# Fourier-domain gating with residual, then two-scale reduced attention, per image

A Trainium2 kernel in raw Bass, and a series of changes to it. Each change is traced through the code, then its result is given.

The host code builds one instruction list per engine with `Queue`: each counted `do` adds 1 to that engine's semaphore and returns a token, each `dma` adds 16 to its own semaphore, and a token passed to a later call becomes a `wait_ge` unless that queue has already waited for as high a count. Per image, PE matmuls take `Z` through a DFT, ACT, DVE and Pool form and apply `GATE` to `RE` and `IM`, and the inverse is added to `Z` as `XF`. PE transposes turn `XF` into `XFT`, from which two strided convolutions with `TAP1` and `TAP2` make the reduced keys and values, while `stage` makes split bf16 queries that SP copies into `QS`. The attention loop takes maxima, exponentials, weighted sums and a projection added into `Z`. Buffers such as `R1`, `R2`, `R4`, `R6` and `W` and the eight PSUM banks are reused between phases, so the tokens and the order within each engine's queue separate one use from the next.

## The inputs

The reference program's inputs, by name, type and shape:

~~~text
x: float32 [16, 64, 128, 128]
L0_conv_lpf: float32 [7]
L1_conv_fg_w1: float32 [16, 64]
L1_conv_fg_w2: float32 [64, 16]
L1_conv_q_w: float32 [64, 64]
L1_conv_q_b: float32 [64]
L1_conv_sr1_w: float32 [64, 64, 8, 8]
L1_conv_sr1_b: float32 [64]
L1_conv_ln1_g: float32 [64]
L1_conv_ln1_b: float32 [64]
L1_conv_kv1_w: float32 [64, 128]
L1_conv_kv1_b: float32 [128]
L1_conv_sr2_w: float32 [64, 64, 16, 16]
L1_conv_sr2_b: float32 [64]
L1_conv_ln2_g: float32 [64]
L1_conv_ln2_b: float32 [64]
L1_conv_kv2_w: float32 [64, 128]
L1_conv_kv2_b: float32 [128]
L1_conv_dw_w: float32 [64, 1, 3, 3]
L1_conv_proj_w: float32 [64, 64]
L1_conv_proj_b: float32 [64]
~~~

## The kernel

This version passes the check below. Parts that the changes do not touch are left out, as marked.

~~~python
from contextlib import ExitStack
import numpy as np
import concourse.bass as bass
from concourse import mybir
F32 = mybir.dt.float32
BF16 = mybir.dt.bfloat16
ALU = mybir.AluOpType
ACT = mybir.ActivationFunctionType
AX = mybir.AxisListType
B, C, S = 16, 64, 128
NPIX = S * S
HALF = NPIX // 2
RANK = NPIX // 2
KH = 65
CK = 87
STEPS = 26
AHEAD = 2
NP = 4
CUTS = [HALF * i // NP for i in range(NP + 1)]
MIDS = [a + int(0.4375 * (b - a)) for a, b in zip(CUTS, CUTS[1:])]
SIGNED = sum(b - m for m, b in zip(MIDS, CUTS[1:]))
REMW = np.array([61, 62, 63, 64, 65, 66, 125, 126, 127])
REMY = np.array([128, 129, 130, 131, 132, 256, 257, 258, 259, 260])
BIG = 1.0e30
SMALL = {}
_off = 0
for _n, _w in (("ident", 128), ("pair", 128), ("ones64", 64), ("cdft", 128), ("sdft", 128), ("nsdft", 128),
               ("fdft", 128), ("edft", 128), ("phalf", 128),
               ("ut", 261), ("dt", 384), ("d0", 64), ("d1", 64), ("ur", 80), ("w1", 32), ("w2", 128), ("qw", 128), ("qb", 1),
               ("sr1b", 1), ("sr2b", 1), ("ln1g", 1), ("ln1b", 1), ("ln2g", 1), ("ln2b", 1),
               ("kv1w", 128), ("kv2w", 128), ("k1b", 1), ("v1b", 1), ("k2b", 1), ("v2b", 1),
               ("dw", 9), ("pw", 128)):
    SMALL[_n] = (_off, _w)
    _off += _w
NSMALL = _off
class Queue:
    def __init__(self, sem):
        self.sem, self.count, self.ops, self.seen = sem, 0, [], {}
    def wait(self, *tokens):
        for t in tokens:
            if t is not None and self.seen.get(t[0], 0) < t[1]:
                self.seen[t[0]] = t[1]
                self.ops.append(lambda e, t=t: e.wait_ge(t[0], t[1]))
    def do(self, fn, *tokens, inc=True):
        self.wait(*tokens)
        if not inc:
            self.ops.append(fn)
            return None
        self.count += 1
        self.ops.append(lambda e: fn(e).then_inc(self.sem, 1))
        return (self.sem, self.count)
    def dma(self, sem, n, out, in_, *tokens):
        self.wait(*tokens)
        self.ops.append(lambda e: e.dma_start(out, in_).then_inc(sem, 16))
        return (sem, 16 * n)
    def run(self, e):
        for op in self.ops:
            op(e)
def program(nc, x, lev, msel, xh, small, sr1w, sr2w, restw, out, nb=B):
    ctx = ExitStack()
    with ctx:
        def sb(name, shape, dt=F32):
            return ctx.enter_context(nc.sbuf_tensor(name, shape, dt))
        def sem(name):
            return ctx.enter_context(nc.semaphore(name))
# ... lines 66 to 70 left out
        Z = sb("Z", [128, C, S])
        R4 = sb("R4", [128, 8448])
        W = sb("Wk", [128, 3072])
# ... lines 74 to 78 left out
        KST = sb("KST", [104, 4, 320], BF16)
        identb = sb("identb", [128, 128], BF16)
        ps = ctx.enter_context(nc.psum_tensor("ps", [128, 8, 512], F32))
        def c(name, rows=128):
            o, w = SMALL[name]
            return cst[0:rows, o:o + w]
        xc = R6[:, :]
        junk = R5[:, 0:1024].bitcast(BF16)
# ... lines 87 to 89 left out
        XH = R2[:, 0:C * S].rearrange("p (c w) -> p c w", c=C)
        RE = R1[:, 0:C * KH].rearrange("p (c k) -> p c k", c=C)
        IM = R1[:, C * KH:2 * C * KH].rearrange("p (c k) -> p c k", c=C)
        MAG = R4[:, 0:66 * C].rearrange("p (k c) -> p k c", c=C)
        GATE = R4[:, 66 * C:132 * C].rearrange("p (k c) -> p k c", c=C)
        MAGT = R2[:, 0:33 * 128]
        HID = R2[0:32, 33 * 128:66 * 128]
        XF = R2[:, 0:S * C].rearrange("p (w c) -> p w c", c=C)
        XFT = R4[:, 0:64 * S].rearrange("p (v h) -> p v h", h=S)
        PB = R1[:, :].rearrange("p (b k n) -> p b k n", b=2, k=10)
        T1 = [W[:, 261 * i:261 * i + 261] for i in range(2)]
        Y = [W[:, 522 + 522 * i:1044 + 522 * i].rearrange("p (j n) -> p j n", j=2) for i in range(2)]
        VT = [W[:, 1566 + 261 * i:1827 + 261 * i] for i in range(2)]
        YR = [W[0:80, 2088 + 261 * i:2349 + 261 * i] for i in range(2)]
        T1R = W[0:72, 2610:2871]
        dr = R4[0:80, 7296:8320].rearrange("p (k n) -> p k n", k=8)
        XR = [W[:, 2872 + 72 * i:2944 + 72 * i].rearrange("p (g w) -> p g w", g=8) for i in range(2)]
        V = [R4[0:CK, 4224 + 1536 * i:5760 + 1536 * i].rearrange("p (i g n) -> p i g n", i=3, g=4) for i in range(2)]
        S1 = [W[:, 512 * i:512 * i + 512].rearrange("p (g k) -> p g k", g=4) for i in range(2)]
        SQR = [W[:, 1024 + 260 * i:1284 + 260 * i].rearrange("p (g k) -> p g k", g=4) for i in range(2)]
        SQI = [W[:, 1544 + 260 * i:1804 + 260 * i].rearrange("p (g k) -> p g k", g=4) for i in range(2)]
        A1 = [W[:, 512 * i:512 * i + 512].rearrange("p (g k) -> p g k", g=4) for i in range(2)]
        A2 = [W[:, 1024 + 512 * i:1536 + 512 * i].rearrange("p (g k) -> p g k", g=4) for i in range(2)]
        RR = [W[:, 2048 + 512 * i:2560 + 512 * i] for i in range(2)]
        XS, XQ, XN, KK = (R2[0:64, 320 * i:320 * i + 320] for i in range(4))
        VS = R2[0:64, 1280:1664]
        KS = R2[0:64, 1664:2144].bitcast(BF16).rearrange("p (l k) -> p l k", l=3)
        VX = R2[:, 2944:3328].rearrange("p (b k) -> p b k", b=12)
        XP = R2[:, 2944:3264]
        VP1 = R2[0:64, 2144:2468].rearrange("p (a b) -> p a b", a=18)
        VP2 = R2[0:64, 2468:2568].rearrange("p (a b) -> p a b", a=10)
        QL = R2[:, 3328:4352].bitcast(BF16)
        TAP1 = R1[:, 0:2048].rearrange("p (t o) -> p t o", o=64)
        TAP2 = R1[:, 2048:10240].rearrange("p (t o) -> p t o", o=64)
        QH = R5[:, 0:1024].bitcast(BF16)
        QM = R5[:, 1024:2048].bitcast(BF16)
        QS = [R6[0:104, 4096 * i:4096 * i + 4096].bitcast(BF16)
              .rearrange("p (h n) -> p h n", h=4) for i in range(2)]
        QS.append(R2[0:104, 4352:8448].bitcast(BF16).rearrange("p (h n) -> p h n", h=4))
        MX = [R2[:, 2576 + 16 * i:2592 + 16 * i].rearrange("p (a b) -> p a b", a=4) for i in range(2)]
        M8 = [R2[:, 2608 + 16 * i:2624 + 16 * i].bitcast(BF16).rearrange("p (a b c) -> p a b c", a=4, c=2)
              for i in range(2)]
        RD = [R2[:, 2640 + 16 * i:2656 + 16 * i].rearrange("p (a b) -> p a b", a=4) for i in range(2)]
        RX = [R2[:, 512 * i:512 * i + 512] for i in range(2)]
        MR = [W[0:8, 2560 + 256 * i:2816 + 256 * i].bitcast(BF16) for i in range(2)]
        OR = [W[:, 512 * i:512 * i + 512] for i in range(2)]
        ON = W[:, 1024:1536]
        RS = [W[:, 1536 + 512 * i:2048 + 512 * i] for i in range(2)]
# ... lines 138 to 144 left out
        def queues():
            return [Queue(x) for x in sems] + [Queue(None)]
        def load_next(sp, it, *after):
            xr = x[bass.ds(it, 1), :, :].rearrange("a c (t n) -> (a t) c n", t=2)
            for t in range(2):
                tok = sp.dma(s_xc, t + 1, xc[64 * t:64 * t + 64, :], xr[t, :, :], *after)
            return tok
# ... lines 152 to 227 left out
        def loop(it):
# ... lines 229 to 247 left out
            def slot(n=1):
                for _ in range(n):
                    next(med, None)
            def rest_in(r):
                k = r % 2
                for w0, w1, o in ((61, 67, 0), (125, 128, 6)):
                    tX[r] = pool.do(lambda e, w0=w0, w1=w1, o=o: e.tensor_copy(
                        XR[k][:, :, o:o + w1 - w0], XH[:, 8 * r:8 * r + 8, w0:w1]), add[r], tR.get(r - 2))
            def rest_up(r):
                p = pe.do(lambda e: e.matmul(ps[0:72, 7, 0:261], lhsT=XR[r % 2].rearrange("p g w -> p (g w)"), rhs=ut,
                                             start=True, stop=True), tX[r], bk7[0])
                bk7[0] = tR[r] = dve.do(lambda e: e.tensor_copy(T1R, ps[0:72, 7, 0:261]), p, tR.get(r - 1))
            def rest_up2(r):
                p = pe.do(lambda e: e.matmul(ps[0:80, 7, 0:261], lhsT=c("ur", 72), rhs=T1R, start=True, stop=True),
                          tR[r], bk7[0])
                bk7[0] = tR[r] = act.do(lambda e: e.activation(YR[r % 2], ps[0:80, 7, 0:261], ACT.Relu, scale=4.0),
                                        p, freeYR[r % 2])
            for n in range(C + 6):
# ... lines 266 to 297 left out
                if 0 <= m < C and m % 4 == 3:
                    gq, vb = m // 4, (m // 4) % 2
                    for i in range(3):
                        p = pe.do(lambda e, i=i, vb=vb: e.matmul(ps[:, 6, :], lhsT=dt[:, i, :], rhs=V[vb][:, i, :, :],
                                                                 start=i == 0, stop=i == 2), tV[m], fD, inc=i == 2)
                    freeV[vb] = p
                    tZ[gq] = fD = dve.do(lambda e, gq=gq: e.tensor_copy(
                        Z[:, 4 * gq:4 * gq + 4, :], ps[:, 6, :].rearrange("p (g w) -> p g w", g=4)), p, (s_out, 16))
                m = n - 2
                if 0 <= m < C:
                    k, r = m % 2, m // 8
                    for j in range(2):
                        o = slice(64 * j, 64 * j + 64)
                        pe.do(lambda e, k=k, j=j, o=o: e.matmul(ps[o, 3 + k, 0:261], lhsT=c(f"d{j}"), rhs=Y[k][:, j, :],
                                                                start=True, stop=False), tB[m], tR[r], t_dr, fC[k], inc=False)
                    for j in range(2):
                        o = slice(64 * j, 64 * j + 64)
                        p = pe.do(lambda e, k=k, m=m, r=r, o=o: e.matmul(ps[o, 3 + k, 0:261], lhsT=dr[:, m % 8, o], rhs=YR[r % 2],
                                                                         start=False, stop=True), inc=j == 1)
                    freeY[k] = p
                    if m % 8 == 7:
# ... lines 319 to 328 left out
            for n in range(17):
                slot(1)
                if n < 16:
                    k = n % 2
                    for i in range(4):
                        p = pe.do(lambda e, n=n, i=i, k=k: e.matmul(
                            ps[:, k, 128 * i:128 * i + 128], lhsT=Z[:, 4 * n + i, :], rhs=c("fdft"),
                            start=True, stop=True), tZ[n], f1[k], inc=i == 3)
                    tS[n] = f1[k] = dve.do(lambda e, k=k: e.tensor_copy(
                        S1[k], ps[:, k, :].rearrange("p (g k) -> p g k", g=4)), p, freeS[k], freeT[0], freeT[1], freeY[0], freeY[1], freeVT[0], freeVT[1])
                m = n - 1
                if m >= 0:
# ... lines 341 to 343 left out
                    pe.do(lambda e, k=k, pr=pr: e.matmul(pr, lhsT=c("cdft"), rhs=S1[k][:, :, 0:65],
                                                         start=True, stop=False), tS[m], fr[k], fi[k], inc=False)
                    p1 = pe.do(lambda e, k=k, pr=pr: e.matmul(pr[:, :, 1:64], lhsT=c("sdft"), rhs=S1[k][:, :, 65:128],
                                                              start=False, stop=True))
                    pe.do(lambda e, k=k, pi=pi: e.matmul(pi, lhsT=c("nsdft"), rhs=S1[k][:, :, 0:65],
                                                         start=True, stop=False), inc=False)
                    p2 = pe.do(lambda e, k=k, pi=pi: e.matmul(pi[:, :, 1:64], lhsT=c("cdft"), rhs=S1[k][:, :, 65:128],
                                                              start=False, stop=True))
                    freeS[k] = p2
                    act.do(lambda e, m=m, pr=pr: e.activation(RE[:, 4 * m:4 * m + 4, :], pr, ACT.Copy), p1)
                    a = fr[k] = act.do(lambda e, k=k, pr=pr: e.activation(SQR[k], pr, ACT.Square), freeQ[k], freeY[0], freeY[1], freeVT[0], freeVT[1])
                    tR[m] = a
                    b = fi[k] = dve.do(lambda e, m=m, pi=pi: e.tensor_copy(IM[:, 4 * m:4 * m + 4, :], pi), p2)
                    tI[m] = b
                    q1 = pool.do(lambda e, m=m, k=k: e.tensor_tensor(SQI[k], IM[:, 4 * m:4 * m + 4, :],
# ... lines 359 to 364 left out
            tT = []
            for grp in range(9):
                k = grp % 2
                np_ = 4 if grp < 8 else 1
                for i in range(np_):
                    p = pe.do(lambda e, grp=grp, i=i, k=k: e.transpose(
                        ps[:, 5 + k, 128 * i:128 * i + 128],
                        MAG[:, 2 * (4 * grp + i):2 * (4 * grp + i) + 2, :].rearrange("p k c -> p (k c)"),
                        c("ident")), tq, mz, bk[k], inc=i == np_ - 1)
                bk[k] = dve.do(lambda e, grp=grp, np_=np_, k=k: e.tensor_copy(
                    MAGT[:, 512 * grp:512 * grp + 128 * np_], ps[:, 5 + k, 0:128 * np_]), p, add[7], freeT[0], freeT[1], tX[7])
                tT.append(bk[k])
            lT = bk
            bk = [f1[0], f1[1]]
            tH = []
            for grp in range(9):
                k, w = grp % 2, 512 if grp < 8 else 128
                p = pe.do(lambda e, grp=grp, k=k, w=w: e.matmul(ps[0:32, k, 0:w], lhsT=c("w1"),
                                                                rhs=MAGT[:, 512 * grp:512 * grp + w],
                                                                start=True, stop=True), tT[grp], bk[k])
                bk[k] = act.do(lambda e, grp=grp, k=k, w=w: e.activation(HID[:, 512 * grp:512 * grp + w],
                                                                         ps[0:32, k, 0:w], ACT.Gelu), p)
                tH.append(bk[k])
                slot(1)
            lH = bk
            bk = [fr[0], fr[1]]
            tG = None
            for grp in range(9):
                k, np_ = grp % 2, 4 if grp < 8 else 1
                for i in range(np_):
                    pp = 4 * grp + i
                    p = pe.do(lambda e, pp=pp, i=i, k=k: e.matmul(
                        ps[:, 2 + k, 128 * i:128 * i + 128], lhsT=HID[:, 128 * pp:128 * pp + 128], rhs=c("w2", 32),
                        start=True, stop=True), tH[grp], bk[k], inc=i == np_ - 1)
                tG = bk[k] = act.do(lambda e, grp=grp, np_=np_, k=k: e.activation(
                    GATE[:, 8 * grp:8 * grp + 2 * np_, :].rearrange("p k c -> p (k c)"),
                    ps[:, 2 + k, 0:128 * np_], ACT.Sigmoid), p)
            lG = bk
            bI = [lH[0], lH[1]]
            bJ = [lG[0], lG[1]]
            freeA, freeR = [p, p], [p, p]
            tP, tX, tRR = {}, {}, {}
            gt = GATE.rearrange("p k c -> p c k")
            for n in range(18):
                if n < 16:
                    k, s4 = n % 2, slice(4 * n, 4 * n + 4)
                    a1 = dve.do(lambda e, k=k, s4=s4: e.tensor_tensor(A1[k][:, :, 0:65], RE[:, s4, :],
                                                                      gt[:, s4, 0:65], ALU.mult), tG, freeA[k], tR[n], tM)
                    a2 = dve.do(lambda e, k=k, s4=s4: e.scalar_tensor_tensor(
                        A2[k][:, :, 0:65], IM[:, s4, :], -1.0, gt[:, s4, 0:65], ALU.mult, ALU.mult), tI[n])
                    a3 = pool.do(lambda e, k=k, s4=s4: e.tensor_tensor(A1[k][:, :, 65:128], IM[:, s4, 1:64],
                                                                       gt[:, s4, 1:64], ALU.mult), tG, freeA[k], tI[n])
                    a4 = pool.do(lambda e, k=k, s4=s4: e.tensor_tensor(A2[k][:, :, 65:128], RE[:, s4, 1:64],
                                                                       gt[:, s4, 1:64], ALU.mult), tR[n])
                    tP[n] = (a1, a2, a3, a4)
                m = n - 1
                if 0 <= m < 16:
                    k = m % 2
                    for i in range(4):
                        o = ps[:, k, 128 * i:128 * i + 128]
                        pe.do(lambda e, o=o, i=i, k=k: e.matmul(o, lhsT=A1[k][:, i, :], rhs=c("cdft"),
                                                                start=True, stop=False), *tP[m], bI[k], inc=False)
                        p = pe.do(lambda e, o=o, i=i, k=k: e.matmul(o, lhsT=A2[k][:, i, :], rhs=c("sdft"),
                                                                    start=False, stop=True), inc=i == 3)
                    freeA[k] = p
                    tRR[m] = bI[k] = act.do(lambda e, k=k: e.activation(RR[k], ps[:, k, :], ACT.Copy), p, freeR[k])
                m = n - 2
                if 0 <= m:
                    k = m % 2
                    p = pe.do(lambda e, k=k: e.matmul(ps[:, 2 + k, :], lhsT=c("edft"), rhs=RR[k],
                                                      start=True, stop=True), tRR[m], bJ[k])
                    freeR[k] = p
                    slot(1)
                    tX[m] = bJ[k] = dve.do(lambda e, m=m, k=k: e.tensor_tensor(
                        XF[:, :, 4 * m:4 * m + 4].rearrange("p w g -> p g w"),
                        ps[:, 2 + k, :].rearrange("p (g w) -> p g w", g=4), Z[:, 4 * m:4 * m + 4, :], ALU.add), p)
            lJ, lI = bJ, bI
            t_w1 = sp.dma(s_w1, 1, TAP1[:, :, :], sr1w, a1, a2, a3, a4)
            t_w2 = [sp.dma(s_w2[i], 1, TAP2[:, 43 * i:min(43 * i + 43, 128), :], sr2w[:, 43 * i:min(43 * i + 43, 128), :])
                    for i in range(3)]
            for _ in med:
                pass
            bk = [lT[1], done[0]]
            tF = []
            pT = []
            for grp in range(16):
                k = grp % 2
                for i in range(4):
                    v = 4 * grp + i
                    p = pe.do(lambda e, v=v, i=i, k=k: e.transpose(
                        ps[:, 6 + k, 128 * i:128 * i + 128], XF[:, 2 * v:2 * v + 2, :].rearrange("p w c -> p (w c)"),
                        c("ident")), tX[15], bk[k], inc=i == 3)
                o = XFT[:, 4 * grp:4 * grp + 4, :]
                src = ps[:, 6 + k, :].rearrange("p (v h) -> p v h", h=S)
                if k:
                    bk[k] = act.do(lambda e, o=o, src=src: e.activation(o, src, ACT.Copy), p, a2, a4, tX[15])
                else:
                    bk[k] = dve.do(lambda e, o=o, src=src: e.tensor_copy(o, src), p, a2, a4, tX[15])
                tF.append(bk[k])
            lF = bk
            NU = 8
            b6, b7 = lF[0], lF[1]
            tL, tN, tE, tQm, tU, tMD, tR1, tM8 = {}, {}, {}, {}, {}, {}, {}, {}
            freeU, freeP, freeOR, freeRS, freeMX, freeM8, freeON, freeRD = {}, [None] * 2, [None] * 2, [None] * 2, \
                [None] * 2, [None] * 2, None, [None] * 2
            oo, _ = SMALL["qw"]
            def stage(g, j):
                nonlocal b6
                v0, o = 16 * g + 4 * j, 512 * j
                p = pe.do(lambda e: e.matmul(ps[:, 6, :], lhsT=c("qw"), rhs=XFT[:, v0:v0 + 4, :], start=True, stop=True),
                          b6, lF[0], lF[1])
                gone = [tL[u][0] for u in (2 * g - 2, 2 * g - 1) if u >= 0]
                a = act.do(lambda e: e.activation(QH[:, o:o + 512], ps[:, 6, :], ACT.Identity, bias=c("qb")),
                           p, p1, *gone)
                r = RS[j % 2]
                a = b6 = dve.do(lambda e: e.scalar_tensor_tensor(r, ps[:, 6, :], c("qb"), QH[:, o:o + 512],
                                                                 ALU.add, ALU.subtract), a, freeRS[j % 2])
                a = pool.do(lambda e: e.tensor_copy(QM[:, o:o + 512], r), a, *gone)
                freeRS[j % 2] = pool.do(lambda e: e.tensor_tensor(QL[:, o:o + 512], r, QM[:, o:o + 512], ALU.subtract), a)
                tQm[g] = freeRS[j % 2]
            def load_unit(u, a=0, b=24):
                g, par, k = u // 2, u % 2, u % 3
                for n in range(a, b):
                    r, h = n // 4, n % 4
                    r0 = 64 * par + 16 * h
                    t_ = sp.dma(s_qs[k], 24 * (u // 3) + n + 1, QS[k][16 * r:16 * r + 16, h, :],
                                (QH, QH, QH, QM, QM, QL)[r][r0:r0 + 16, :], tQm[g], freeU.get(u - 3))
                tL[u] = (t_,)
            def maxima(u, s4, i):
                t = 4 * u + s4
                k, h0, blk_, bq = t % 2, 2 * (i % 2), i // 2, i % 2
                for r in range(2):
                    q = QS[u % 3][0:96, h0 + r, 512 * s4 + 128 * blk_:512 * s4 + 128 * blk_ + 128]
                    p = pe.do(lambda e, q=q, r=r: e.matmul(ps[:, 2 + 2 * bq + r, 0:320], lhsT=q, rhs=KST[0:96, h0 + r, :],
                                                           start=True, stop=True),
                              tL[u][0], tK, bM[bq], inc=r == 1)
                bM[bq] = dve.do(lambda e: e.tensor_reduce(MX[k][:, blk_, h0:h0 + 2],
                                                          ps[:, 2 + 2 * bq:4 + 2 * bq, 0:320], axis=AX.X, op=ALU.max), p)
            def split_max(u, s4):
                t = 4 * u + s4
                k = t % 2
                a = dve.do(lambda e: e.tensor_copy(M8[k][:, :, :, 0], MX[k]), *bM, freeM8[k])
                tM8[t] = dve.do(lambda e: e.tensor_tensor(M8[k][:, :, :, 1], MX[k], M8[k][:, :, :, 0], ALU.subtract), a)
            def lay_max(u, s4):
# ... lines 509 to 512 left out
                for i in range(4):
                    p = pe.do(lambda e, i=i: e.transpose(pb[0:8, 128 * i:128 * i + 128],
                                                         M8[k][:, i, :, :].rearrange("p a b -> p (a b)"), identb[:, :]),
                              a, b6, inc=i == 3)
                freeM8[k] = p
                a = b6 = act.do(lambda e: e.activation(MR[k], pb[0:8, :], ACT.Copy), p, tN.get(t - 2))
                n = 4 * (t // 2)
                for h in range(4):
                    n += 1
                    tN[t] = sp.dma(s_m[k], n, QS[u % 3][96:104, h, 512 * s4:512 * s4 + 512], MR[k], a, freeU.get(u - 3))
            def scores(t, w):
                u, s4, k, g2 = t // 4, t % 4, t % 2, w % 2
                if w < 8:
                    h, c0 = w // 2, 128 * (w % 2)
                    p = pe.do(lambda e: e.matmul(ps[:, g2, :], lhsT=KST[:, h, c0:c0 + 128],
                                                 rhs=QS[u % 3][:, h, 512 * s4:512 * s4 + 512], start=True, stop=True),
                              tN[t], tL[u][0], bS[g2])
                else:
                    for r in range(2):
                        h = 2 * (w - 8) + r
                        p = pe.do(lambda e, h=h, r=r: e.matmul(
                            ps[64 * r:64 * r + 64, g2, :], lhsT=KST[:, h, 256:320],
                            rhs=QS[u % 3][:, h, 512 * s4:512 * s4 + 512], start=True, stop=True), bS[g2], inc=r == 1)
                if w == 9:
                    freeU[u] = p
                tE[t] = bS[g2] = act.do(lambda e: e.activation(PB[:, k, w, :], ps[:, g2, :], ACT.Exp),
                                        p, freeP[k])
            def weigh(t, i):
                nonlocal b7
                k = t % 2
                for h in range(4):
                    src = 2 * h + i if i < 2 else 8 + h // 2
                    p = pe.do(lambda e, h=h, src=src: e.matmul(
                        ps[32 * h:32 * h + 32, 7, :], lhsT=VX[:, 4 * i + h, :], rhs=PB[:, k, src, :],
                        start=i == 0, stop=i == 2), tE[t], b7, tV, inc=i == 2 and h == 3)
                if i == 2:
                    freeP[k] = p
                    tU[t] = b7 = act.do(lambda e: e.activation(OR[k], ps[:, 7, :], ACT.Copy), p, freeOR[k])
            def denominators(t):
                nonlocal b6
                k = t % 2
                for i in range(4):
                    p = pe.do(lambda e, i=i: e.transpose(ps[:, 6, 128 * i:128 * i + 128], OR[k][:, 128 * i:128 * i + 128],
                                                         c("ident")), tU[t], b6, inc=i == 3)
                b6 = dve.do(lambda e: e.reciprocal(
                    RD[k], ps[:, 6, :].rearrange("p (a h d) -> p a h d", a=4, h=4)[:, :, :, 16]), p, tR1.get(t - 2))
                tR1[t] = pool.do(lambda e: e.tensor_copy(
                    RX[k].rearrange("p (a h d) -> p a h d", a=4, h=4), RD[k].unsqueeze(3).to_broadcast([128, 4, 4, 32])),
                    b6, freeRD[k], tK)
            def normalise(t):
                nonlocal b6
                k = t % 2
                for i in range(4):
                    p = pe.do(lambda e, i=i: e.transpose(ps[:, 6, 128 * i:128 * i + 128], RX[k][:, 128 * i:128 * i + 128],
                                                         c("ident")), tR1[t], b6, inc=i == 3)
                freeRD[k] = p
                freeOR[k] = tMD[t] = b6 = dve.do(lambda e: e.tensor_tensor(ON, OR[k], ps[:, 6, :], ALU.mult), p, freeON)
            def project_out(t):
                nonlocal b6, freeON
                u, s4 = t // 4, t % 4
                w0 = 2 * (16 * (u // 2) + 4 * s4) + u % 2
                for i in range(4):
                    p = pe.do(lambda e, i=i: e.matmul(ps[:, 6, 128 * i:128 * i + 128], lhsT=ON[:, 128 * i:128 * i + 128],
                                                      rhs=c("pw"), start=True, stop=True), tMD[t], b6, inc=i == 3)
                freeON = p
                zz = Z[:, :, w0:w0 + 7:2].rearrange("p c w -> p w c")
                b6 = dve.do(lambda e: e.tensor_tensor(
                    zz, ps[:, 6, :].rearrange("p (w c) -> p w c", w=4)[:, :, 0:64], zz, ALU.add), p)
                return b6
            for j in range(4):
                stage(0, j)
            load_unit(0)
            for n in range(32):
                i, j, r = n // 4, n % 4, 64 * (n % 2)
                p1 = pe.do(lambda e, n=n, i=i, j=j, r=r: e.matmul(
                    ps[r:r + 64, 0, 0:256].rearrange("p (a b) -> p a b", a=16), lhsT=TAP1[:, n, :],
                    rhs=XFT[:, j::4, i::8], start=n < 2, stop=n >= 30), *lF, lI[0], t_w1, inc=n == 31)
            for n in range(128):
                i, j, r = n // 8, n % 8, 64 * (n % 2)
                p2 = pe.do(lambda e, n=n, i=i, j=j, r=r: e.matmul(
                    ps[r:r + 64, 1, 0:64].rearrange("p (a b) -> p a b", a=8), lhsT=TAP2[:, n, :],
                    rhs=XFT[:, j::8, i::16], start=n < 2, stop=n >= 126), lI[1], t_w2[n // 43], inc=n == 127)
            vz = dve.do(lambda e: e.memset(R2[0:64, 2144:2568], 0.0), *lF)
            a1 = act.do(lambda e: e.activation(XP[:, 0:256], ps[:, 0, 0:256], ACT.Copy), p1, *lF)
            a = dve.do(lambda e: e.tensor_copy(XP[:, 256:320], ps[:, 1, 0:64]), p2)
            p = pe.do(lambda e: e.matmul(ps[0:64, 2, 0:320], lhsT=c("pair")[:, 0:64], rhs=XP, start=True, stop=True),
                      a, a1, lJ[0])
            dve.do(lambda e: e.tensor_scalar(XS[:, 0:256], ps[0:64, 2, 0:256], c("sr1b", 64), None, ALU.add), p)
            a = dve.do(lambda e: e.tensor_scalar(XS[:, 256:320], ps[0:64, 2, 256:320], c("sr2b", 64), None, ALU.add))
            p = pe.do(lambda e: e.matmul(ps[0:64, 0, 0:320], lhsT=c("ones64", 64), rhs=XS[:, :], start=True, stop=True), a)
            a = dve.do(lambda e: e.tensor_tensor(XS[:, :], XS[:, :], ps[0:64, 0, 0:320], ALU.subtract), p)
            a = dve.do(lambda e: e.tensor_tensor(XQ[:, :], XS[:, :], XS[:, :], ALU.mult), a)
            p = pe.do(lambda e: e.matmul(ps[0:64, 1, 0:320], lhsT=c("ones64", 64), rhs=XQ[:, :], start=True, stop=True), a)
            a = dve.do(lambda e: e.tensor_scalar(XQ[:, :], ps[0:64, 1, 0:320], 1e-5, None, ALU.add), p)
            a = act.do(lambda e: e.activation(XQ[:, :], XQ[:, :], ACT.Sqrt), a)
            a = dve.do(lambda e: e.reciprocal(XQ[:, :], XQ[:, :]), a)
            a = dve.do(lambda e: e.tensor_tensor(XN[:, :], XS[:, :], XQ[:, :], ALU.mult), a)
            segs = ((0, 256, "1", VP1, 16), (256, 320, "2", VP2, 8))
            for s0, s1, n, vp, w in segs:
                b = dve.do(lambda e, s0=s0, s1=s1, n=n: e.tensor_scalar(
                    XN[:, s0:s1], XN[:, s0:s1], c(f"ln{n}g", 64), c(f"ln{n}b", 64), ALU.mult, ALU.add), a)
            tap = {}
            for i, (s0, s1, n, vp, w) in enumerate(segs):
                o, _ = SMALL[f"kv{n}w"]
                p = pe.do(lambda e, s0=s0, s1=s1, o=o, i=i: e.matmul(ps[0:64, 4 * i, s0:s1], lhsT=cst[0:64, o:o + 64],
                                                                rhs=XN[:, s0:s1], start=True, stop=True), b)
# ... lines 619 to 627 left out
            a = dve.do(lambda e: e.tensor_copy(KS[:, 0, :], KK), a)
            a1 = dve.do(lambda e: e.tensor_tensor(XQ, KK, KS[:, 0, :], ALU.subtract), a)
            a = dve.do(lambda e: e.tensor_copy(KS[:, 1, :], XQ), a1)
            a = dve.do(lambda e: e.tensor_tensor(KS[:, 2, :], XQ, KS[:, 1, :], ALU.subtract), a)
            fK = [a, a]
            for h in range(4):
                for l in range(3):
                    p = pe.do(lambda e, h=h, l=l: e.matmul(ps[0:96, h % 2, 0:320], lhsT=selk[:, l, h, :],
                                                           rhs=KS[:, l, :], start=l == 0, stop=l == 2),
                              a, tap[1], fK[h % 2], inc=l == 2)
                tK = fK[h % 2] = act.do(lambda e, h=h: e.activation(KST[0:96, h, :], ps[0:96, h % 2, 0:320], ACT.Copy), p)
            for i, (s0, s1, n, vp, w) in enumerate(segs):
                dst = VS[:, 0:256] if n == "1" else VS[:, 256:320]
                dst = dst.rearrange("p (a b) -> p a b", a=w)
                o9, _ = SMALL["dw"]
                av, before = tap[i], [tap[1], tap[1]]
                for t9 in range(9):
                    dx, dy = t9 // 3, t9 % 3
                    sc = cst[0:64, o9 + 3 * dy + dx:o9 + 3 * dy + dx + 1]
                    win = vp[:, dx:dx + w, dy:dy + w]
                    part = (XS, XN)[t9 % 2][:, 0:w * w].rearrange("p (a b) -> p a b", a=w) if t9 else dst
                    m = pool.do(lambda e, part=part, win=win, sc=sc: e.tensor_scalar(part, win, sc, None, ALU.mult),
                                before[t9 % 2], av if t9 == 0 else None)
                    if t9:
                        m = before[t9 % 2] = pool.do(lambda e, dst=dst, part=part: e.tensor_tensor(dst, dst, part, ALU.add),
                                                     m, av)
                    av = m
# ... lines 655 to 662 left out
            for i in range(3):
                p = pe.do(lambda e, i=i: e.transpose(ps[:, 7, 64 * i:64 * i + 64], VS[:, 128 * i:128 * i + 128],
                                                     c("ident", 64)[:, 0:64]), av, b7, inc=i == 2)
            a0 = [dve.do(lambda e: e.memset(VX[:, 0:8, 16:32], 1.0)), dve.do(lambda e: e.memset(VX[:, 8:12, :], 0.0)),
                  dve.do(lambda e: e.memset(VX[:, 0:8, 0:16], 0.0))]
            for r in range(2):
                a0.append(dve.do(lambda e, r=r: e.memset(VX[64 * r:64 * r + 64, 8 + r:12:2, 16:32], 1.0), *a0))
            for i in range(2):
                dve.do(lambda e, i=i: e.tensor_copy(
# ... lines 672 to 676 left out
            b7 = tV
            load_unit(1)
            last, late = None, None
            NT = 4 * NU
            for t in range(NT + 2):
                u, s4 = t // 4, t % 4
                nu, ns = (t + AHEAD) // 4, (t + AHEAD) % 4
                live, prev, done2 = t < NT, 0 <= t - 1 < NT, t >= 2
                todo = [lambda i=i: maxima(nu, ns, i) for i in range(8)] if nu < NU and live else []
                stages = u // 2 + 1 if live and u % 2 == 0 and s4 in (1, 2) and u // 2 + 1 < 4 else 0
                def some():
                    if todo:
                        todo.pop(0)()
# ... lines 690 to 719 left out
                late = (nu, ns) if nu < NU and live else None
            sp.wait(last)
            sp.ops.append(lambda e: e.sem_clear(s_out))
            sp.ops.append(lambda e: e.dma_start(ob.rearrange("a h n -> (a h) n"),
                                                Z[:, :, :].rearrange("p c w -> p (c w)")).then_inc(s_out, 16))
        def finish():
            with nc.Block() as blk:
                blk.sync(lambda e: sp.run(e))
                blk.gpsimd(lambda e: pool.run(e))
                blk.scalar(lambda e: act.run(e))
                blk.vector(lambda e: dve.run(e))
                blk.tensor(lambda e: pe.run(e))
        def clear(*more):
            for q in sems + s_xh + s_qs + s_m + s_w2 + [s_xc, s_w1, s_dr, *more]:
                nc.sync.sem_clear(q)
            nc.all_engine_barrier()
# ... lines 736 to 743 left out
        o1 = dve.do(lambda e: e.memset(ones[:, :], 1.0))
        dve.ops.append(lambda e: e.memset(st[:, 60:61], 0.0).then_inc(s_out, 16))
        pe.wait(t_c, o1)
        done.clear()
# ... lines 748 to 757 left out
def host_layout(inp):
    g = {k[8:] if k.startswith("L") else k: np.asarray(v) for k, v in inp.items()}
    sm = np.zeros((128, NSMALL), np.float32)
    def put(name, a, r0=0):
        o, w = SMALL[name]
        sm[r0:r0 + a.shape[0], o:o + a.shape[1]] = a
# ... lines 764 to 808 left out
    put("qb", np.tile(g["q_b"], 2).reshape(128, 1))
# ... lines 810 to 817 left out
    def taps(w, k):
        return np.ascontiguousarray(w.reshape(64, 64, k, k // 2, 2).transpose(4, 1, 2, 3, 0).reshape(128, k * k // 2, 64))
# ... lines 820 to 830 left out
def kernel(**inputs):
    import concourse.bacc as _bacc
    from concourse.bass_utils import run_bass_kernel_spmd as _run
    nc = _bacc.Bacc("TRN2", target_bir_lowering=False, num_devices=1)
    arrays = host_layout(inputs)
    args = [nc.dram_tensor(k, a.shape, F32, kind="ExternalInput").ap() for k, a in arrays.items()]
    args.append(nc.dram_tensor("out_dram", (B, S, C * S), F32, kind="ExternalOutput").ap())
    program(nc, *args)
    r = _run(nc, [arrays], core_ids=[0])
    return np.ascontiguousarray(r.results[0]["out_dram"].reshape(B, S, C, S).transpose(0, 2, 1, 3))
~~~

## The check

Each version is built for the chip and then run in the instruction-level simulator with its race detector on. The run must end, and the outputs must be finite and agree with the reference within bounds. A version can fail by a data race (a PSUM bank conflict among them), a semaphore race, a deadlock, NaN or inf, wrong values, a read of memory that it has not written, or a refusal by the build. The simulator fills memory that was never written with NaN and refuses most reads of bytes that still belong to an earlier tile.

## Change 1, to the kernel above

~~~diff
--- before.py
+++ after.py
@@ -452,11 +452,11 @@
                 for i in range(4):
                     v = 4 * grp + i
                     p = pe.do(lambda e, v=v, i=i, k=k: e.transpose(
-                        ps[:, 6 + k, 128 * i:128 * i + 128], XF[:, 2 * v:2 * v + 2, :].rearrange("p w c -> p (w c)"),
+                        ps[:, 4 + k, 128 * i:128 * i + 128], XF[:, 2 * v:2 * v + 2, :].rearrange("p w c -> p (w c)"),
                         c("ident")), tX[15], bk[k], inc=i == 3)
                 o = XFT[:, 4 * grp:4 * grp + 4, :]
-                src = ps[:, 6 + k, :].rearrange("p (v h) -> p v h", h=S)
-                if k:
+                src = ps[:, 4 + k, :].rearrange("p (v h) -> p v h", h=S)
+                if k % 2:
                     bk[k] = act.do(lambda e, o=o, src=src: e.activation(o, src, ACT.Copy), p, a2, a4, tX[15])
                 else:
                     bk[k] = dve.do(lambda e, o=o, src=src: e.tensor_copy(o, src), p, a2, a4, tX[15])
~~~

The transposes of `XF` into `XFT` now write PSUM banks 4 and 5 instead of 6 and 7, with the waits in `bk` left as they were. Two things are to be checked: whether every earlier reader of banks 4 and 5 has finished before the first transposes write them, and whether the next writers of banks 4 to 7 wait for the last readers of those banks.

`bk = [lT[1], done[0]]` now gives `lT[1]` to bank 4 and `done[0]` to bank 5, although the `MAGT` copies left bank 5 under `lT[0]`. Every transpose also waits for `tX[15]`, the last `XF` add. That token is a count on DVE's one semaphore, and VectorE is strict FIFO, so it covers every earlier DVE read of PSUM, the nine `MAGT` copies and the copies out of `pi` included. The last `edft` matmul already made PE wait for `tRR[15]`, a higher count than any earlier ACT read. Banks 4 and 5 are therefore free of those readers.

`lF = bk` holds the DVE copy of group 14 from bank 4 and the ACT copy of group 15 from bank 5. The next PE work, `stage`, waits for `b6, lF[0], lF[1]`, so later PE writes, such as `ps[0:64, 4 * i, s0:s1]` and `maxima` in banks 2 to 5, follow both. PE took `lT[1]` for bank 6 at group 0 and `done[0]` for bank 7 at group 1, before `stage` writes bank 6 or the `VS` transposes write bank 7.

Verdict: it passes the check.

Result: the version passed the check.

## Change 2, to the kernel above

~~~diff
--- before.py
+++ after.py
@@ -582,6 +582,7 @@
             for j in range(4):
                 stage(0, j)
             load_unit(0)
+            load_unit(1)
             for n in range(32):
                 i, j, r = n // 4, n % 4, 64 * (n % 2)
                 p1 = pe.do(lambda e, n=n, i=i, j=j, r=r: e.matmul(
~~~

A call `load_unit(1)` is added directly after `load_unit(0)`, and the later `load_unit(1)` before the main loop stays. Two things are to be checked: whether the counts that `load_unit` waits for on `s_qs[1]` match all the DMAs that increment it, and whether every DMA into `QS[1]` is ordered against the accesses of `QS[1]` and the `stage` writes to `QH`, `QM` and `QL`.

For `u = 1`, `u // 3` is 0, so each call hands out `24 * (u // 3) + n + 1`, that is 1 to 24, ending at a wait of 384. Two calls issue 48 DMAs, which raise `s_qs[1]` by 768. A wait for 384 can then be met by a mixture of both calls, and unit 4, whose tokens are 25 to 48, would find 768 already reached. This miscount matters to the later waits for those tokens; an earlier conflict comes first.

The second call's first DMA copies `QH[64:80]` into `QS[1][0:16, 0, :]`, the same destination as the first call's first DMA. Its tokens are `tQm[0]`, already seen by SP, and `freeU.get(u - 3)`, which is None for -2. Neither names `s_qs[1]`. The Trainium skill's page "DMA: Bandwidth & Descriptors" states that two DMAs on one queue are not ordered in their writes; only a completion wait orders them. The two writes into `R6` race. Since both move the same bytes, that overlap alone would leave the same values; the miscounted waits could let a later access through early.

Verdict: it fails with a data race.

Result: the version failed with a data race.

~~~text
RaceCondition: Single-core race (core 0)
WRITE(R6) without proper synchronization with prior op WRITE(R6) that updates s_qs1 to 16, but this WRITE only waited on s_qs1 >= 0. Both are SDMA packets (numbered per (queue, engine) ring, over the whole run, in the order their producers registered them): prior is packets on HWDGE queue of SP (qSPDynamicHW) engines 0,1,2,3,4,5,6,7,8,9,10,11,12,13,14,15 (#44 on engine 0); current is packets on HWDGE queue of SP (qSPDynamicHW) engines 0,1,2,3,4,5,6,7,8,9,10,11,12,13,14,15 (#76 on engine 0): same ring (engine 0), but no packet from #44 up to (not including) #76 carries DMB or WB, and a bit on t [cut]
[cut]
~~~

## Change 3, on top of change 1

~~~diff
--- before.py
+++ after.py
@@ -14,6 +14,7 @@
 KH = 65
 CK = 87
 STEPS = 26
+ORDER = [*range(33, 65), *range(33), *range(65, 128)]
 AHEAD = 2
 NP = 4
 CUTS = [HALF * i // NP for i in range(NP + 1)]
@@ -404,6 +405,7 @@
             bJ = [lG[0], lG[1]]
             freeA, freeR = [p, p], [p, p]
             tP, tX, tRR = {}, {}, {}
+            t_w2 = [None] * 3
             gt = GATE.rearrange("p k c -> p c k")
             for n in range(18):
                 if n < 16:
@@ -417,6 +419,9 @@
                     a4 = pool.do(lambda e, k=k, s4=s4: e.tensor_tensor(A2[k][:, :, 65:128], RE[:, s4, 1:64],
                                                                        gt[:, s4, 1:64], ALU.mult), tR[n])
                     tP[n] = (a1, a2, a3, a4)
+                    if n == 7:
+                        t_w1 = sp.dma(s_w1, 1, TAP1[:, :, :], sr1w, *tP[7])
+                        t_w2[1] = sp.dma(s_w2[1], 1, TAP2[:, 33:65, :], sr2w[:, 33:65, :])
                 m = n - 1
                 if 0 <= m < 16:
                     k = m % 2
@@ -439,16 +444,14 @@
                         XF[:, :, 4 * m:4 * m + 4].rearrange("p w g -> p g w"),
                         ps[:, 2 + k, :].rearrange("p (g w) -> p g w", g=4), Z[:, 4 * m:4 * m + 4, :], ALU.add), p)
             lJ, lI = bJ, bI
-            t_w1 = sp.dma(s_w1, 1, TAP1[:, :, :], sr1w, a1, a2, a3, a4)
-            t_w2 = [sp.dma(s_w2[i], 1, TAP2[:, 43 * i:min(43 * i + 43, 128), :], sr2w[:, 43 * i:min(43 * i + 43, 128), :])
-                    for i in range(3)]
+            t_w2[0] = sp.dma(s_w2[0], 1, TAP2[:, 0:33, :], sr2w[:, 0:33, :], *tP[15])
+            t_w2[2] = sp.dma(s_w2[2], 1, TAP2[:, 65:128, :], sr2w[:, 65:128, :])
             for _ in med:
                 pass
-            bk = [lT[1], done[0]]
+            bk = [lT[0], lT[0], lT[1], done[0]]
             tF = []
-            pT = []
             for grp in range(16):
-                k = grp % 2
+                k = grp % 4
                 for i in range(4):
                     v = 4 * grp + i
                     p = pe.do(lambda e, v=v, i=i, k=k: e.transpose(
@@ -460,8 +463,7 @@
                     bk[k] = act.do(lambda e, o=o, src=src: e.activation(o, src, ACT.Copy), p, a2, a4, tX[15])
                 else:
                     bk[k] = dve.do(lambda e, o=o, src=src: e.tensor_copy(o, src), p, a2, a4, tX[15])
-                tF.append(bk[k])
-            lF = bk
+            lF = bk[2:4]
             NU = 8
             b6, b7 = lF[0], lF[1]
             tL, tN, tE, tQm, tU, tMD, tR1, tM8 = {}, {}, {}, {}, {}, {}, {}, {}
~~~

Part of the tap loads moves to `n == 7`, `TAP2` is split at 33 and 65, and the `XF` transposes rotate over banks 4 to 7; the convolution loops stay. Two things are to be checked: whether `tP[7]` covers every reader of the `RE` and `IM` words that the early DMAs overwrite, and whether `t_w2[n // 43]` makes each matmul wait for the DMA that fills `TAP2[:, n, :]`.

`tP[7]` ends channels 28 to 31, and the FIFO queues of DVE and Pool make its counts cover channels 0 to 31: `R1` words 0 to 2079 of `RE` and 4160 to 6239 of `IM`. `TAP1` overwrites words 0 to 2047 and `TAP2[:, 33:65, :]` words 4160 to 6207. The early DMAs stay inside what has been read.

The second convolution loop waits for `t_w2[n // 43]`, whose index changes at 43 and 86, while the DMAs now change at 33 and 65. Taps 33 to 42 wait for `t_w2[0]` but read slice 1. They are still covered: slice 1 was issued before slice 0, both span 128 partitions and so all 16 engines, and the Trainium skill's page "DMA: Bandwidth & Descriptors" has an engine's semaphore write land after all its earlier writes.

Tap 65 has no such cover. It waits for `t_w2[1]`, while its words, from 2048 + 65 · 64 = 6208 of `R1`, are filled by `t_w2[2]`, issued last. PE waits for `s_w2[2]` only at tap 86, so taps 65 to 85 can read words that still hold `IM`.

Verdict: it fails with a data race.

Result: the version failed with a data race.

~~~text
RaceCondition: Single-core race (core 0)
READ(R1) without proper synchronization with prior op WRITE(R1) that updates s_w22 to 16, but this READ only waited on s_w22 >= 0. The prior op is SDMA packets on HWDGE queue of SP (qSPDynamicHW) engines 0,1,2,3,4,5,6,7,8,9,10,11,12,13,14,15 (#19 on engine 0).
Prior Instruction I-1154 :  SP DMACopy out=[dt.float32@R1_set+6208:[[10240, 128], [1, 4032]]] in=[dt.float32@sr2_in_set+4160:[[8192, 128], [1, 4032]]] queue=qSPDynamicHW mode=Copy oob_is_err=True cce_op=AluOpType.bypass single_packet=False ant_dge_precooked=True  update:S[s_w22]+=16
[cut]
~~~
